# A change to a kernel

A Trainium2 kernel in raw Bass. Each change is traced through the code before it is run; then its result is given, and at the end why.

## The inputs

From the reference program:

~~~python
kernel_name = 'mk_prb_d2_jaxref_r8_79d5a0'
~~~

The reference program's inputs, by name, type and shape:

~~~text
L0_attn_hidden_states: float32 [1, 1024, 512]
L0_attn_Wq: float32 [512, 512]
L0_attn_Wkv: float32 [512, 32]
L0_attn_Wo: float32 [512, 512]
L0_ffn_qweight: int32 [8, 512, 16]
L0_ffn_lut4: float32 [512, 16]
L0_ffn_lut8: float32 [512, 256]
L0_ffn_bias: float32 [512]
L1_attn_wq: float32 [4096, 512]
L1_attn_wk: float32 [1024, 512]
L1_attn_wv: float32 [1024, 512]
L1_attn_wo: float32 [512, 4096]
L1_ffn_gate_w: float32 [1376, 512]
L1_ffn_up_w: float32 [1376, 512]
L1_ffn_down_w: float32 [512, 1376]
L1_ffn_gate_a: float32 [16, 512]
L1_ffn_gate_b: float32 [1376, 16]
L1_ffn_up_a: float32 [16, 512]
L1_ffn_up_b: float32 [1376, 16]
L1_ffn_down_a: float32 [16, 1376]
L1_ffn_down_b: float32 [512, 16]
~~~

## The kernel

This version passes the check below. Parts that the changes do not touch are left out, as marked.

~~~python
from contextlib import ExitStack
import concourse.bass as bass
from concourse import mybir
ALU = mybir.AluOpType
ACT = mybir.ActivationFunctionType
AX = mybir.AxisListType
F32 = mybir.dt.float32
F32R = mybir.dt.float32r
BF16 = mybir.dt.bfloat16
I32 = mybir.dt.int32
P = 128
# ... lines 12 to 17 stand in the diff
K_ROWS, T_ROWS, AUX = 121, 124, 112
QPARTS = (0, 1, 0, 1, 0, 1, 2)
KPARTS = (0, 0, 1, 1, 2, 2, 0)
PT0 = 4
CODES_AT = (1, 1, 2, 2, 2, 2, 1, 5)
# ... lines 23 to 38 left out
def products(pe, out, left, right, first, last):
    (lh, ll), (rh, rl) = left, right
    pe.matmul(out, lh, rh, start=first, stop=False)
    pe.matmul(out, lh, rl, start=False, stop=False)
    return pe.matmul(out, ll, rh, start=False, stop=last)
def build(nc, a):
    ctx = ExitStack()
    with ctx:
        def sb(name, shape, dt):
            return ctx.enter_context(nc.sbuf_tensor(name, shape, dt))
        keep = {
            "resid": sb("resid", [P, ST, D], F32),
            "xth": sb("xth", [P, DT, S], F32R),
            "xtl": sb("xtl", [P, DT, S], F32R),
            "identf": sb("identf", [P, P], F32),
# ... lines 54 to 62 left out
class Norm:
    def __init__(self, nc, ctx, keep, name, xn, bank):
        def sb(n, shape, dt=F32):
            return ctx.enter_context(nc.sbuf_tensor(name + n, shape, dt))
        def sem(n):
            return ctx.enter_context(nc.semaphore(name + n))
        self.x, self.xn, self.bank = keep["resid"], xn, bank
        self.xth, self.xtl, self.identf = keep["xth"], keep["xtl"], keep["identf"]
        self.stats, self.mv = keep["stats"], sb("mv", [P, ST, 2])
        self.veps, self.sd, self.r = sb("veps", [P, ST]), sb("sd", [P, ST]), sb("r", [P, ST])
        self.t, self.rstd = sb("t", [P, ST]), self.r
        self.step = sem("norm_step")
# ... lines 75 to 81 stand in the diff
                arrived(dve, st)
                n = step.inc(nc.vector.bn_stats(self.stats[:, st, :], self.x[:, st, :]))
        for st in range(ST):
            if arrived:
                dve.wait_ge(self.step, st + 1)
# ... lines 87 to 92 stand in the diff
        n = step.inc(nc.vector.tensor_tensor(self.t[:], self.r[:], self.r[:], ALU.mult))
        dve.wait_ge(self.step, n)
        n = step.inc(nc.vector.tensor_tensor(self.t[:], self.t[:], self.veps[:], ALU.mult))
        dve.wait_ge(self.step, n)
        n = step.inc(nc.vector.tensor_scalar(self.t[:], self.t[:], -0.5, 1.5, ALU.mult, ALU.add))
        dve.wait_ge(self.step, n)
        n = step.inc(nc.vector.tensor_tensor(self.rstd[:], self.r[:], self.t[:], ALU.mult))
        dve.wait_ge(self.step, n)
        def low(st):
            dve.wait_ge(self.turned, st + 1)
            dve.wait_ge(self.high_ready, st + 1)
            nc.vector.tensor_tensor(self.xtl[:, :, st * P:(st + 1) * P], self.bank(st).rearrange("p (c s) -> p c s", c=DT),
                                    self.xth[:, :, st * P:(st + 1) * P].bitcast(F32), ALU.subtract).then_inc(self.low_ready, 1)
        for st in range(ST):
            nc.vector.tensor_scalar(self.xn[:, st, :], self.x[:, st, :], self.mv[:, st, 0:1], self.rstd[:, st:st + 1],
                                    ALU.subtract, ALU.mult).then_inc(self.xn_ready, 1)
            if st >= 2:
# ... lines 110 to 117 stand in the diff
            last.then_inc(self.turned, 1)
    def scalar_sqrt(self, nc, act):
        act.wait_ge(self.veps_ready, 1)
        nc.scalar.activation(self.sd[:], self.veps[:], ACT.Sqrt).then_inc(self.sd_ready, 1)
    def scalar_high(self, nc, act):
        for st in range(ST):
            act.wait_ge(self.turned, st + 1)
            nc.scalar.activation(self.xth[:, :, st * P:(st + 1) * P], self.bank(st).rearrange("p (c s) -> p c s", c=DT),
                                 ACT.Copy).then_inc(self.high_ready, 1)
# ... lines 127 to 136 left out
def layer0(nc, a, keep):
    ctx = ExitStack()
    with ctx:
        def sb(name, shape, dt=F32):
            return ctx.enter_context(nc.sbuf_tensor(name, shape, dt))
        def sem(name):
            return ctx.enter_context(nc.semaphore(name))
        resid, xth, xtl = keep["resid"], keep["xth"], keep["xtl"]
        identf, identb, masku = keep["identf"], keep["identb"], keep["masku"]
        ps = ctx.enter_context(nc.psum_tensor("ps0", [P, 8, 512], F32))
        def bank(b):
            return ps[:, b % 8, :]
        xn = sb("xn0", [P, ST, D])
        bits = xn[:, 0:DT, :].rearrange("p c n -> p (c n)").bitcast(I32)
        woraw = xn[:, DT:2 * DT, :]
        norm = Norm(nc, ctx, keep, "l0_", xn, bank)
# ... lines 153 to 171 left out
        with ExitStack() as early:
            def sbe(name, shape, dt=F32):
                return early.enter_context(nc.sbuf_tensor(name, shape, dt))
            wkv = sbe("wkv", [P, DT, 2 * HD0])
            vrows = sbe("vrows", [P, S])
            wkh, wkl = sbe("wkh", [P, DT, P], F32R), sbe("wkl", [P, DT, P], F32R)
            rest = sbe("rest", [P, 2, BLK])
            parts_sb = [sbe(f"part{i}", [P, 2, S], BF16) for i in range(3)]
            sel = sbe("sel", [P, 8, 3, AUX], BF16)
        with ExitStack() as late:
            def sbl(name, shape, dt=F32):
                return late.enter_context(nc.sbuf_tensor(name, shape, dt))
            woh, wol = sbl("woh", [P, DT, D], F32R), sbl("wol", [P, DT, D], F32R)
            atth, attl = sbl("atth", [P, 2, DT, P], F32R), sbl("attl", [P, 2, DT, P], F32R)
# ... lines 186 to 192 left out
        x_in = [sem(f"x_in{i}") for i in range(4)]
        const_in, wkv_in, wq_in, wo_in = sem("const_in"), sem("wkv_in"), sem("wq_in"), sem("wo_in")
        aux_in, qw_in, lut_in, bias_in = sem("aux_in"), sem("qw_in"), sem("lut_in"), sem("bias_in")
        esq_ready, mask_ready = sem("esq_ready"), sem("mask_ready")
        wk_high, wk_low, wq_high, wq_low, wo_high, wo_low = (sem(n) for n in ("wk_high", "wk_low", "wq_high", "wq_low", "wo_high", "wo_low"))
# ... lines 198 to 209 left out
        wl_turned, wl_high, wl_low = sem("wl_turned"), sem("wl_high"), sem("wl_low")
        att_turned, att_high, att_low = sem("att_turned"), sem("att_high"), sem("att_low")
        o_ps, y_ps, xb_ready, t_ready, x1_ready = (sem(n) for n in ("o_ps", "y_ps", "xb_ready", "t_ready", "x1_ready"))
# ... lines 213 to 233 left out
        def place_bank(i):
            return ps[0:AUX, (7, 0, 1, 2)[i % 4], :]
# ... lines 236 to 263 left out
        def _(sp):
            for i in range(4):
                sp.dma_start(resid[:, 2 * i:2 * i + 2, :], a["x"].rearrange("(t p) d -> p t d", p=P)[:, 2 * i:2 * i + 2, :]).then_inc(x_in[i], 16)
            sp.dma_start(identf[:], a["identf"]).then_inc(const_in, 16)
            sp.dma_start(identb[:], a["identb"]).then_inc(const_in, 16)
            sp.dma_start(masku[:], a["masku"]).then_inc(const_in, 16)
            sp.dma_start(wkv[:], a["wkv0"].rearrange("(c p) n -> p c n", p=P)).then_inc(wkv_in, 16)
# ... lines 271 to 274 left out
            sp.dma_start(qstack[AUX:K_ROWS, :, :], a["qaux"]).then_inc(aux_in, 16)
            sp.dma_start(kstack[AUX:T_ROWS, :], a["kaux"]).then_inc(aux_in, 16)
            sp.dma_start(biasb[:], a["bias"].partition_broadcast(P)).then_inc(bias_in, 16)
            sp.wait_ge(norm.turned, ST)
# ... lines 279 to 284 left out
                for i in range(3):
                    sp.dma_start(qstack[K_ROWS + i:K_ROWS + i + 1, :, t * P:(t + 1) * P], mrows[:, i, :]).then_inc(m_rows, 16)
            sp.wait_ge(head_done, HG0 * ST + 1)
            sp.dma_start(luth, a["lut8"].rearrange("(c p) k -> p c k", p=P)).then_inc(luth_in, 16)
            sp.wait_ge(luth_in, 16)
# ... lines 290 to 298 stand in the diff
                                    (xth[:, c, b * BLK:(b + 1) * BLK], xtl[:, c, b * BLK:(b + 1) * BLK]), c == 0, c == DT - 1)
                last.then_inc(k_ps, 1)
            pe.wait_ge(wq_low, DT)
            def project_q(qt):
                for n in (NB * qt, NB * qt + 1):
# ... lines 304 to 306 left out
                    for c in range(DT):
                        last = products(pe, q_bank(n), (wqh[:, c, qt * P:(qt + 1) * P], wql[:, c, qt * P:(qt + 1) * P]),
                                        (xth[:, c, b * BLK:(b + 1) * BLK], xtl[:, c, b * BLK:(b + 1) * BLK]), c == 0, c == DT - 1)
# ... lines 310 to 328 left out
            for st in range(ST):
                pe.wait_ge(v_rows, st // (ST // NB) + 1)
                last = nc.tensor.transpose(ps[:, 2, st * 32:(st + 1) * 32], vrows[96:128, st * P:(st + 1) * P], identf[96:128, 96:128])
# ... lines 332 to 339 left out
            nc.tensor.transpose(ps[0:1, 4, 0:P], maskf[:], identf[:]).then_inc(any_turned, 1)
# ... lines 341 to 352 left out
            def m_turn(t):
# ... lines 354 to 357 left out
                nc.tensor.transpose(ps[0:H0, TURNB, 0:P], negm[:, t % 2, :], identf[:]).then_inc(m_turned, 1)
            def t_scores(t, hg, kt, odd):
# ... lines 360 to 369 left out
                if kt == t:
                    last = pe.matmul(out, masku[:],
                                     identb[:].unsqueeze(1).to_broadcast([P, 4, P]), start=False, stop=True)
# ... lines 373 to 411 left out
            def turn(t, hg):
# ... lines 413 to 417 left out
                nc.tensor.transpose(ps[:, TURNB, 0:P], acc_sb[:], identf[:]).then_inc(acc_turned, 1)
# ... lines 419 to 431 left out
            for t in range(ST):
                groups(pe, t, unit_group)
            turn(ST, 0)
            pe.wait_ge(wl_step, 1 + CODES_L * HG0)
            for ot in range(DT):
# ... lines 437 to 464 stand in the diff
            with pe.If(some > 0):
                pe.wait_ge(rare_w, 1)
                for ot in range(DT):
                    for c in range(DT):
                        last = nc.tensor.transpose(ps[:, c, ot * P:(ot + 1) * P], wl[:, ot, c * P:(c + 1) * P], identf[:])
                last.then_inc(rare_turned, 1)
                pe.wait_ge(rare_split, 2 * DT)
                for t in range(ST):
                    if t >= 2:
                        pe.wait_ge(rare_used, 2 * t - 2)
                    for c in range(DT):
                        last = products(pe, ps[:, 6 + t % 2, :], (xth[:, c, t * P:(t + 1) * P], xtl[:, c, t * P:(t + 1) * P]),
                                        (wlh[:, c, :], wll[:, c, :]), c == 0, c == DT - 1)
# ... lines 478 to 492 stand in the diff
                    act.wait_ge(esq_ready, st)
                nc.scalar.activation(rest[:, 0, :], xn[:, st, :], ACT.Square, accum_out=esq[:, st:st + 1]).then_inc(esq_ready, 1)
            act.wait_ge(esq_ready, ST)
            nc.scalar.activation(enorm[:], esq[:], ACT.Sqrt).then_inc(esq_ready, 1)
            def two_parts(src, scale, n, out0, out1):
                nc.scalar.activation(out0, src, ACT.Copy, scale=scale).then_inc(kq_part[0], 1)
                act.wait_ge(kq_rest, n + 1)
                nc.scalar.activation(out1, rest[:, n % 2, :], ACT.Copy).then_inc(kq_part[1], 1)
            for b in range(NB):
                act.wait_ge(k_ps, b + 1)
                cols = slice(b * BLK, (b + 1) * BLK)
                nc.scalar.activation(vrows[96:128, cols], ps[96:128, b, :], ACT.Copy).then_inc(v_rows, 1)
                two_parts(bank(b), 1.0, b, parts_sb[0][:, 0, cols], parts_sb[1][:, 0, cols])
            def q_parts(qt):
                for n in (NB * qt, NB * qt + 1):
# ... lines 508 to 510 left out
                    two_parts(q_bank(n), HD0 ** -0.5, NB + n, parts_sb[0][:, (qt + 1) % 2, cols], parts_sb[1][:, (qt + 1) % 2, cols])
# ... lines 512 to 514 left out
            nc.scalar.activation(vaug[:, :, 0:HD0], ps[:, 2, 0:ST * 32].rearrange("p (t d) -> p t d", t=ST)[:, :, HD0:32],
                                 ACT.Copy).then_inc(v_ready, 1)
            for qt in range(4):
                if qt < 3:
                    q_parts(qt + 1)
                for h in range(8):
                    i = QT_PLACES * qt + NB * h
                    act.wait_ge(place_filled, i + 1)
                    nc.scalar.activation(qstack[0:AUX, 8 * qt + h, 0:BLK], place_bank(i), ACT.Copy).then_inc(placed[0], 1)
# ... lines 524 to 530 left out
            def unit_group(t, hg, odd, following):
# ... lines 532 to 541 left out
                nc.scalar.activation(acc_sb[:], ps[:, ACCB, 0:P], ACT.Copy).then_inc(acc_copied, 1)
# ... lines 543 to 547 left out
            for t in range(ST):
                groups(act, t, unit_group)
                if t == 1:
                    act.wait_ge(wo_in, 16)
                    for c in range(DT):
                        nc.scalar.activation(woh[:, c, :], woraw[:, c, :], ACT.Copy).then_inc(wo_high, 1)
            act.wait_ge(wl_turned, 1)
            for c in range(DT):
                nc.scalar.activation(wlh[:, c, :], bank(c), ACT.Copy).then_inc(wl_high, 1)
            for t in range(ST):
# ... lines 558 to 564 stand in the diff
            nc.vector.memset(vaug[:], 0.0).then_inc(v_init, 1)
# ... lines 566 to 577 stand in the diff
                    dve.wait_ge(kq_part[2], n - 1)
                nc.vector.scalar_tensor_tensor(out=rest[:, n % 2, :], in0=src, scalar=scale, in1=part0,
                                               op0=ALU.mult, op1=ALU.subtract).then_inc(kq_rest, 1)
                dve.wait_ge(kq_rest, n + 1)
                dve.wait_ge(kq_part[1], n + 1)
                nc.vector.tensor_tensor(part2, rest[:, n % 2, :], part1, ALU.subtract).then_inc(kq_part[2], 1)
# ... lines 584 to 587 left out
            def add_plane(level):
# ... lines 589 to 591 left out
                else:
                    nc.vector.scalar_tensor_tensor(out=idx[:], in0=bits, scalar=float(1 << level),
                                                   in1=idx[:], op0=ALU.mult, op1=ALU.add).then_inc(idx_step, 1)
                dve.wait_ge(idx_step, level + 1)
            dve.wait_ge(qw_in, 16)
            dve.wait_ge(norm.turned, ST)
# ... lines 598 to 600 left out
            for b in range(NB):
                dve.wait_ge(k_ps, b + 1)
                cols = slice(b * BLK, (b + 1) * BLK)
                parts(bank(b), 1.0, b, *(part[:, 0, cols] for part in parts_sb))
# ... lines 605 to 610 left out
            for t in range(ST - 1):
                nc.vector.tensor_copy(kstack[0:AUX, tri(t):tri(t + 1)], kstack[0:AUX, whole:whole + (t + 1) * P]).then_inc(k_placed, 1)
            def q_parts(qt):
                for n in (NB * qt, NB * qt + 1):
# ... lines 615 to 617 left out
                    parts(q_bank(n), HD0 ** -0.5, NB + n, *(part[:, (qt + 1) % 2, cols] for part in parts_sb))
            q_parts(0)
            for qt in range(4):
                if qt < 3:
                    q_parts(qt + 1)
                for h in range(8):
                    i = QT_PLACES * qt + NB * h + 1
                    dve.wait_ge(place_filled, i + 1)
                    nc.vector.tensor_copy(qstack[0:AUX, 8 * qt + h, BLK:S], place_bank(i)).then_inc(placed[1], 1)
# ... lines 627 to 661 left out
            def split_max(t):
# ... lines 663 to 668 left out
                nc.vector.tensor_tensor(mrest, src, mrows[:, 0, :], ALU.subtract).then_inc(any_step, 1)
# ... lines 670 to 672 left out
                nc.vector.tensor_tensor(mrows[:, 2, :], mrest, mrows[:, 1, :], ALU.subtract).then_inc(m_split, 1)
            def normalise(t, hg):
# ... lines 675 to 677 left out
                nc.vector.reciprocal(rden[:], src[:, :, HD0]).then_inc(norm_step, 1)
                dve.wait_ge(norm_step, u + 1)
                if isinstance(hg, int) and hg == 0:
                    dst = xn[:, t - 1, (H0 - 4) * HD0:H0 * HD0]
                else:
                    dst = xn[:, t, bass.ds(hg * 64 - 64, 64)]
                nc.vector.tensor_tensor(dst.rearrange("p (h d) -> p h d", h=4), src[:, :, 0:HD0],
                                        rden[:].unsqueeze(2).to_broadcast([P, 4, HD0]), ALU.mult).then_inc(head_done, 1)
# ... lines 686 to 702 left out
            for t in range(ST):
                if t == DT:
                    dve.wait_ge(wo_low, DT)
# ... lines 706 to 712 left out
            for c in range(DT):
                dve.wait_ge(wl_high, c + 1)
                nc.vector.tensor_tensor(wll[:, c, :], bank(c), wlh[:, c, :].bitcast(F32), ALU.subtract).then_inc(wl_low, 1)
            def next_stats(t):
                dve.wait_ge(x1_ready, t + 1)
                nc.vector.bn_stats(keep["stats"][:, t, :], resid[:, t, :])
            for t in range(ST):
                dve.wait_ge(att_turned, t + 1)
# ... lines 721 to 733 stand in the diff
            some = dve.value_load(flag[0:1, 0:1], min_val=0, max_val=1)
            with dve.If(some > 0):
                step = Count(rare_step)
                dve.wait_ge(luth_in, 16)
                dve.wait_ge(x1_ready, ST)
                def chained(ins):
                    dve.wait_ge(rare_step, step.inc(ins))
                for level in range(NPLANE):
# ... lines 742 to 747 left out
                    else:
                        chained(nc.vector.scalar_tensor_tensor(out=ridx[:], in0=rbits[:], scalar=float(1 << level),
                                                               in1=ridx[:], op0=ALU.mult, op1=ALU.add))
                chained(nc.vector.memset(wl[:], 0.0))
                base, per = step.n, 2 * DT + 1
                with dve.Fori(0, CODES_H) as c:
                    for ot in range(DT):
# ... lines 755 to 757 left out
                        nc.vector.tensor_tensor(wl[:, ot, :], wl[:, ot, :], rhot[:], ALU.add).then_inc(rare_step, 1)
                        dve.wait_ge(rare_step, c * per + (base + 2 * ot + 2))
                    nc.vector.tensor_scalar(ridx[:], ridx[:], -1.0, None, ALU.add).then_inc(rare_step, 1)
# ... lines 761 to 763 left out
                for c in range(DT):
                    nc.vector.tensor_copy(wlh[:, c, :], bank(c)).then_inc(rare_split, 1)
                    dve.wait_ge(rare_split, 2 * c + 1)
                    nc.vector.tensor_tensor(wll[:, c, :], bank(c), wlh[:, c, :].bitcast(F32), ALU.subtract).then_inc(rare_split, 1)
                for t in range(ST):
# ... lines 769 to 771 left out
                    nc.vector.tensor_tensor(rsum[:], ps[:, 6 + t % 2, :], xn[:, t, :], ALU.add).then_inc(rare_used, 1)
                    dve.wait_ge(rare_used, 2 * t + 1)
                    dve.wait_ge(x1_ready, ST)
                    nc.vector.copy_predicated(resid[:, t, :], masks[:, t:t + 1].to_broadcast([P, D]), rsum[:]).then_inc(rare_used, 1)
# ... lines 776 to 779 left out
        def _(pool):
            for c in range(DT):
                pool.wait_ge(wq_high, c + 1)
                nc.gpsimd.tensor_tensor(wql[:, c, :], wl[:, c, :], wqh[:, c, :].bitcast(F32), ALU.subtract).then_inc(wq_low, 1)
# ... lines 784 to 786 left out
            for st in range(ST):
                pool.wait_ge(norm.xn_ready, st + 1)
                nc.gpsimd.tensor_tensor(resid[:, st, :], resid[:, st, :], biasb[:], ALU.add).then_inc(xb_ready, 1)
            def codes(t, hg):
                n = CODES_AT[t]
                for i in range(n):
# ... lines 793 to 798 left out
                    nc.gpsimd.tensor_tensor(flat[:, part], flat[:, part], onehot[:, i % 2, :], ALU.add).then_inc(wl_step, 1)
            for t in range(ST):
# ... lines 801 to 804 left out
                if t == 2:
                    for c in range(DT):
                        pool.wait_ge(wo_high, c + 1)
                        nc.gpsimd.tensor_tensor(wol[:, c, :], woraw[:, c, :], woh[:, c, :].bitcast(F32), ALU.subtract).then_inc(wo_low, 1)
# ... lines 809 to 811 left out
PT_RING, W_RING, RAW_RING = 4, 3, 2
# ... lines 813 to 869 left out
def layer1(nc, a, keep):
    ctx = ExitStack()
    with ctx:
        def sb(name, shape, dt=F32):
            return ctx.enter_context(nc.sbuf_tensor(name, shape, dt))
        def sem(name):
            return ctx.enter_context(nc.semaphore(name))
        resid, xth, xtl = keep["resid"], keep["xth"], keep["xtl"]
        identf, identb, masku = keep["identf"], keep["identb"], keep["masku"]
        ps = ctx.enter_context(nc.psum_tensor("ps1", [P, 8, 512], F32))
        def bank(b):
            return ps[:, b % 8, :]
# ... lines 882 to 887 left out
        raw = sb("raw", [P, RAW_RING, BLK])
        cos, sin = (keep["raw"][:, 2 * i:2 * i + 2, :].rearrange("p b c -> p (b c)") for i in range(2))
        kscale, tscale = sb("kscale", [P, P]), sb("tscale", [P, P])
        negm, rowsum, rinv = sb("negm1", [P, NHEADS]), sb("rowsum", [P, NHEADS]), sb("rinv", [P, NHEADS])
        norm = Norm(nc, ctx, keep, "l1_", None, bank)
        with ExitStack() as early:
            norm.xn = early.enter_context(nc.sbuf_tensor("xn1", [P, ST, D], F32))
        with ExitStack() as late:
            def sbl(name, shape, dt=F32):
                return late.enter_context(nc.sbuf_tensor(name, shape, dt))
# ... lines 898 to 902 left out
        const_in = sem("c1_in")
        raw_in = [sem(f"raw_in{i}") for i in range(RAW_RING)]
# ... lines 905 to 909 left out
        bank_filled, high_ready, low_ready, av_unit = sem("bank_filled"), sem("bk_high"), sem("bk_low"), sem("av_unit")
# ... lines 911 to 952 left out
            return g * SPLIT_GROUP + (SPLIT_FIRST + place_of(g).split[s])
        def free_probabilities(eng, n, g):
            j = n // 2
            if j >= 4:
                u = max(i for i, (jj, _) in enumerate(UNITS) if jj == j - 4)
# ... lines 958 to 972 stand in the diff
            def group(g, chunks):
                for k in range(chunks):
                    sp.wait_ge(w_split, g * CHUNKS + (NCHUNK + k - RAW_RING + 1))
                    if k < G1:
                        load(NCHUNK + k, g, k)
# ... lines 978 to 990 left out
            sp.dma_start(araw[:, 2 * DT:2 * DT + FT - 1, :], a["down_a"][0:(FT - 1) * P, :].rearrange("(c p) r -> p c r", p=P)).then_inc(next_in[2], 16)
            sp.dma_start(araw[0:FLAST, 2 * DT + FT - 1, :], a["down_a"][(FT - 1) * P:FH, :]).then_inc(next_in[2], 16)
            sp.wait_ge(next_in[0], 48)
            sp.wait_ge(next_in[1], 48)
# ... lines 995 to 1007 stand in the diff
                    pe.wait_ge(rope_read, g * 10 + (f - 3))
                elif f < 8:
                    pe.wait_ge(vt_ready, g * 2 + (f - 5))
                else:
# ... lines 1012 to 1014 left out
                for d in range(DT):
                    w = (wh[:, c % W_RING, d * P:(d + 1) * P], wl[:, c % W_RING, d * P:(d + 1) * P])
                    last = products(pe, bank(f % 4), w, (xth[:, d, b * BLK:(b + 1) * BLK], xtl[:, d, b * BLK:(b + 1) * BLK]),
                                    d == 0, d == DT - 1)
                last.then_inc(proj_filled, 1)
            def qk(n, g):
# ... lines 1021 to 1032 left out
                for c0 in range(0, width, BLK):
                    w = max(2 * P, min(BLK, width - c0))
                    k = (k0h[:, 0:w], k0l[:, 0:w]) if t == 0 else (kth[:, c0:c0 + w], ktl[:, c0:c0 + w])
                    products(pe, out[:, c0:c0 + w], q, k, True, c0 + BLK < width)
                pe.matmul(out[:, t * P:(t + 1) * P], identb[:], masku[:], start=False, stop=True).then_inc(qk_filled, 1)
            def bank_free(s, g):
# ... lines 1039 to 1045 left out
                else:
                    pe.wait_ge(low_ready, g * SPLIT_GROUP + (SPLIT_FIRST + place_more.split[past] + 1 - (0 if i >= 2 else SPLIT_GROUP)))
            def turn(u, g):
# ... lines 1049 to 1053 left out
                for kk in range(k, min(k + 2, t + 1)):
                    for i in range(2):
                        last = nc.tensor.transpose(ps[:, b, (2 * (kk - k) + i) * P:(2 * (kk - k) + i + 1) * P],
                                                   pbuf(2 * j + i)[:, kk * P:(kk + 1) * P], identf[:])
                last.then_inc(bank_filled, 1)
            def av(u, g):
# ... lines 1060 to 1063 left out
                pe.wait_ge(low_ready, split_count(("turn", u), g) + 1)
                for kk in range(k, min(k + 2, t + 1)):
                    c = 2 * P * (kk - k)
                    last = products(pe, ps[:, 6 + j % 2, 0:2 * P], (vh[:, kk, :], vl[:, kk, :]),
                                    (ptnh[:, u % PT_RING, c:c + 2 * P], ptnl[:, u % PT_RING, c:c + 2 * P]), kk == 0, kk == t)
                last.then_inc(av_unit, 1)
            def out(o, g):
# ... lines 1071 to 1075 left out
                for h in range(G1):
                    last = products(pe, bank(b), (oth[:, ab, h, :], otl[:, ab, h, :]), (woh[:, h, :], wol[:, h, :]), h == 0, h == G1 - 1)
                last.then_inc(bank_filled, 1)
            def vturn(v, g):
# ... lines 1080 to 1082 left out
                for i in range(4):
                    last = nc.tensor.transpose(ps[:, b, i * P:(i + 1) * P], vt[:, v, i * P:(i + 1) * P], identf[:])
# ... lines 1085 to 1104 left out
        def _(act):
            norm.scalar_sqrt(nc, act)
            norm.scalar_high(nc, act)
            def step(s, g):
                kind, i = s
                if kind == "proj" and i in (2, 3):
                    gg = g + 1
                    act.wait_ge(proj_filled, gg * NFILL + (i + 1))
                    nc.scalar.activation(vt[:, i - 2, :], bank(i), ACT.Copy).then_inc(vt_ready, 1)
                elif kind in ("turn", "vturn"):
                    act.wait_ge(bank_filled, fill_count(s, g) + 1)
                    if kind == "turn":
# ... lines 1117 to 1121 left out
                        nc.scalar.activation(ptnh[:, i % PT_RING, 0:w], ps[:, b, 0:w], ACT.Copy).then_inc(high_ready, 1)
                    else:
# ... lines 1124 to 1126 left out
                        nc.scalar.activation(vh[:, 4 * i:4 * i + 4, :], bank(b).rearrange("p (t d) -> p t d", t=4),
                                             ACT.Copy).then_inc(high_ready, 1)
                elif kind == "av":
                    j, k = UNITS[i]
                    t, p = PAIRS[j]
                    if k + 2 > t:
# ... lines 1133 to 1135 left out
                        nc.scalar.activation(oth[:, ab, 2 * p:2 * p + 2, :], ps[:, 6 + j % 2, 0:2 * P].rearrange("p (h q) -> p h q", h=2),
                                             ACT.Copy).then_inc(o_high, 1)
# ... lines 1138 to 1150 left out
        def _(dve):
# ... lines 1152 to 1156 left out
            norm.vector(nc, dve, None)
            dve.wait_ge(norm.xn_ready, ST)
            dve.wait_ge(const_in, 64)
            def rope(f, g):
# ... lines 1161 to 1167 left out
                src = bank(f % 4)
                nc.vector.scalar_tensor_tensor(out=rota[:, r % 2, :], in0=src, scalar=c, in1=cos[:, cols], op0=ALU.mult, op1=ALU.mult)
                nc.vector.scalar_tensor_tensor(out=rotb[0:64, r % 2, :], in0=src[64:128, :], scalar=c, in1=sin[64:128, cols],
                                               op0=ALU.mult, op1=ALU.mult)
                nc.vector.scalar_tensor_tensor(out=rotb[64:128, r % 2, :], in0=src[0:64, :], scalar=c, in1=sin[0:64, cols],
                                               op0=ALU.mult, op1=ALU.mult).then_inc(rope_read, 1)
                dve.wait_ge(rope_read, gg * 10 + (r + 1))
                nc.vector.tensor_tensor(rota[:, r % 2, :], rota[:, r % 2, :], rotb[:, r % 2, :], ALU.add).then_inc(rotated_ready, 1)
            def step(s, g):
# ... lines 1177 to 1179 left out
                elif kind in ("qk", "qknext"):
# ... lines 1181 to 1185 left out
                    else:
                        free_probabilities(dve, i, gg)
                        nc.vector.tensor_tensor(pbuf(i), qk_banks(i)[:, 0:P], tscale[:], ALU.mult).then_inc(max_step, 1)
                        dve.wait_ge(max_step, gg * 4 + FIRST_TILE.index(i) + 1)
                        nc.vector.tensor_reduce(negm[:, i:i + 1], pbuf(i), AX.X, ALU.max, negate=True).then_inc(max_ready, 1)
                elif kind in ("turn", "vturn"):
                    dve.wait_ge(high_ready, split_count(s, g) + 1)
                    if kind == "turn":
# ... lines 1194 to 1196 left out
                        nc.vector.tensor_tensor(ptnl[:, i % PT_RING, 0:w], ps[:, b, 0:w], ptnh[:, i % PT_RING, 0:w].bitcast(F32),
                                                ALU.subtract).then_inc(low_ready, 1)
                    else:
                        b = bank_of(s, g)
                        nc.vector.tensor_tensor(vl[:, 4 * i:4 * i + 4, :], bank(b).rearrange("p (t d) -> p t d", t=4),
                                                vh[:, 4 * i:4 * i + 4, :].bitcast(F32), ALU.subtract).then_inc(low_ready, 1)
                elif kind == "av":
                    j, k = UNITS[i]
                    t, p = PAIRS[j]
                    if k + 2 > t:
                        dve.wait_ge(o_high, g * NPAIR + (j + 1))
                        ab = j % 2
                        nc.vector.tensor_tensor(otl[:, ab, 2 * p:2 * p + 2, :], ps[:, 6 + j % 2, 0:2 * P].rearrange("p (h q) -> p h q", h=2),
                                                oth[:, ab, 2 * p:2 * p + 2, :].bitcast(F32), ALU.subtract).then_inc(o_low, 1)
                elif kind == "out":
# ... lines 1212 to 1214 left out
                    nc.vector.tensor_tensor(resid[:, t, :], ps[:, bank_of(s, g), :], resid[:, t, :], ALU.add).then_inc(y_added, 1)
# ... lines 1216 to 1223 left out
        def _(pool):
            def split(src, high, low, n):
                pool.sem_inc(waited, 1)
                nc.gpsimd.tensor_scalar(high, src, 1.0, 1.0, ALU.mult, ALU.mult).then_inc(w_high, 1)
                pool.wait_ge(w_high, n)
                nc.gpsimd.tensor_tensor(low, src, high.bitcast(F32), ALU.subtract).then_inc(w_split, 1)
# ... lines 1230 to 1235 stand in the diff
                def chained(ins, n):
                    ins.then_inc(rot_step, 1)
                    pool.wait_ge(rot_step, gg * ROT_STEPS + (base + n))
                cols = slice(f % NB * BLK, (f % NB + 1) * BLK)
                if r == 0:
                    pool.sem_inc(waited, 1)
                    chained(nc.gpsimd.tensor_scalar(k0h[:, 0:P], sums[:, 0:P], 1.0, 1.0, ALU.mult, ALU.mult), 1)
                    chained(nc.gpsimd.tensor_tensor(k0l[:, 0:P], sums[:, 0:P], k0h[:, 0:P].bitcast(F32), ALU.subtract), 2)
                    chained(nc.gpsimd.tensor_tensor(sums[:, 0:P], sums[:, 0:P], kscale[:], ALU.mult), 3)
# ... lines 1245 to 1247 left out
                nc.gpsimd.tensor_tensor(low, sums, high.bitcast(F32), ALU.subtract).then_inc(kq_ready, 1)
            def step(s, g):
                kind, i = s
                gg = g + 1
                if kind == "w":
                    pool.wait_ge(raw_in[i % RAW_RING], gg * (8 * CHUNKS) + 16 * (i // RAW_RING + 1))
# ... lines 1254 to 1257 left out
                    split(raw[:, i % RAW_RING, :], wh[:, i % W_RING, :], wl[:, i % W_RING, :], gg * CHUNKS + (i + 1))
                elif kind == "wo":
                    k = NCHUNK + i
                    pool.wait_ge(raw_in[k % RAW_RING], g * (8 * CHUNKS) + 16 * (k // RAW_RING + 1))
                    pool.wait_ge(y_added, g * NTOK + 1)
                    split(raw[:, k % RAW_RING, :], woh[:, i, :], wol[:, i, :], g * CHUNKS + (k + 1))
                elif kind == "proj" and i not in (2, 3):
                    rotated(i, gg)
            def late_step(s, g):
                kind, n = s
                if kind in ("qk", "qknext") and n % 2 == 1:
                    gg = g + 1 if kind == "qknext" else g
                    pool.wait_ge(rinv_ready, gg * NPAIR + (n // 2 + 1))
# ... lines 1271 to 1277 stand in the diff
    k = 3 * par + which
    if which < 2:
        name = "gate" if which == 0 else "up"
        src = a[name + "_last"] if n < P else a[name + "_main"][j]
        sp.dma_start(raw[:, k, 0:DT * n], src).then_inc(arrived, 16)
    else:
        src = a["down_main"][j] if n == P else a["down_last"]
        sp.dma_start(raw[0:n, k, :], src).then_inc(arrived, 16)
def gated(nc, a, keep):
    ctx = ExitStack()
    with ctx:
        def sb(name, shape, dt=F32):
            return ctx.enter_context(nc.sbuf_tensor(name, shape, dt))
        def sem(name):
            return ctx.enter_context(nc.semaphore(name))
        resid, xth, xtl = keep["resid"], keep["xth"], keep["xtl"]
        ps = ctx.enter_context(nc.psum_tensor("ps2", [P, 8, 512], F32))
# ... lines 1295 to 1327 left out
        def _(sp):
# ... lines 1329 to 1341 left out
            for t in range(ST):
                sp.wait_ge(added, ST * (FT - 1) + t + 2)
                sp.dma_start(a["out"].rearrange("(t p) d -> p t d", p=P)[:, t, :], resid[:, t, :]).then_inc(out_done, 16)
            sp.wait_ge(out_done, 16 * ST)
        @block.tensor
        def _(pe):
            pe.sem_inc(down_filled, 1)
            pe.wait_ge(a_low, 1)
            for g in range(2):
                for b in range(NB):
                    for d in range(DT):
                        last = products(pe, ps[0:RROWS, 4 + 2 * g + b, :], (ah[:, g * DT + d, :], al[:, g * DT + d, :]),
                                        (xth[:, d, b * BLK:(b + 1) * BLK], xtl[:, d, b * BLK:(b + 1) * BLK]), d == 0, d == DT - 1)
                    last.then_inc(xa_filled, 1)
            def gate_up(j, par):
                n = rows(j)
                for b in range(NB):
                    if not (isinstance(j, int) and j == 0):
                        pe.wait_ge(hid_made, j * 2 + (b - 1))
                    for which in range(2):
# ... lines 1362 to 1367 left out
                        for d in range(DT):
                            products(pe, out, (w3h[:, d, :], w3l[:, d, :]),
                                     (xth[:, d, b * BLK:(b + 1) * BLK], xtl[:, d, b * BLK:(b + 1) * BLK]), d == 0, False)
# ... lines 1371 to 1375 left out
            def hidden_a(j, par):
                n = rows(j)
                pe.wait_ge(hid_low, 2 * j + 2)
                for b in range(NB):
# ... lines 1380 to 1384 left out
                    last = products(pe, ps[0:RROWS, 6 + b, :], l, r, start, lastj)
                    if lastj:
                        last.then_inc(ha_filled, 1)
            def down(j, par):
# ... lines 1389 to 1393 left out
                for t in range(ST):
# ... lines 1395 to 1397 left out
                    last = products(pe, out, (hidh[0:n, par, t * P:(t + 1) * P], hidl[0:n, par, t * P:(t + 1) * P]),
# ... lines 1399 to 1402 left out
            def start():
                gate_up(0, 0)
                pe.wait_ge(zero_ready, 1)
                for b in range(NB):
                    pe.matmul(ps[0:RROWS, 6 + b, :], zero[:, 0:RROWS], zero[:, 0:1].to_broadcast([P, BLK]), start=True, stop=False)
# ... lines 1408 to 1414 left out
        def _(act):
            for g in range(2):
                for b in range(NB):
                    act.wait_ge(xa_filled, 2 * g + b + 1)
                    nc.scalar.activation(xa[:, g, b * BLK:(b + 1) * BLK], ps[0:RROWS, 4 + 2 * g + b, :], ACT.Copy).then_inc(xa_high, 1)
            def low_rank(j, par):
# ... lines 1421 to 1424 left out
                nc.scalar.activation(bnow[:, par, :, 0:n], bs[:, 0:2 * FH].bitcast(F32).rearrange("p (w n) -> p w n", w=2)[:, :, cols],
                                     ACT.Copy).then_inc(now_ready, 1)
                tile = slice(2 * DT + j, 2 * DT + j + 1) if isinstance(j, int) else bass.ds(2 * DT + j, 1)
                nc.scalar.activation(anow[:, par, :, :].unsqueeze(2), asplit[:, :, tile, :].bitcast(F32), ACT.Copy).then_inc(now_ready, 1)
            def hidden(j, par):
# ... lines 1430 to 1433 left out
                for b in range(NB):
# ... lines 1435 to 1437 left out
                    nc.scalar.activation(hidh[0:n, par, b * BLK:(b + 1) * BLK], hid[0:n, b, :], ACT.Copy).then_inc(hid_high, 1)
# ... lines 1439 to 1447 left out
            for b in range(NB):
                act.wait_ge(ha_filled, b + 1)
                nc.scalar.activation(ha[:, b * BLK:(b + 1) * BLK], ps[0:RROWS, 6 + b, :], ACT.Copy).then_inc(ha_high, 1)
        @block.vector
        def _(dve):
            dve.sem_inc(added, 1)
            def split_a(c0, c1):
                rep = araw[:, c0:c1, :].unsqueeze(2).to_broadcast([P, c1 - c0, RROWS // RANK, RANK])
# ... lines 1456 to 1458 left out
                nc.vector.tensor_tensor(low, rep, high.bitcast(F32), ALU.subtract).then_inc(a_low, 1)
# ... lines 1460 to 1466 left out
            nc.vector.tensor_tensor(bs[RS:2 * RS, :], braw[RS:2 * RS, :], bs[RS:2 * RS, :].bitcast(F32), ALU.subtract).then_inc(b_ready, 1)
            for g in range(2):
                for b in range(NB):
                    dve.wait_ge(xa_high, 2 * g + b + 1)
                    part = xa[2 * RS:RROWS, g, b * BLK:(b + 1) * BLK]
                    nc.vector.tensor_tensor(part, ps[2 * RS:RROWS, 4 + 2 * g + b, :], part.bitcast(F32), ALU.subtract).then_inc(xa_ready, 1)
# ... lines 1473 to 1479 left out
            def body(j, par):
                if not (isinstance(j, int) and j == FT - 1):
                    hidden(j + 1)
                else:
                    for b in range(NB):
                        dve.wait_ge(ha_high, b + 1)
                        part = ha[2 * RS:RROWS, b * BLK:(b + 1) * BLK]
                        nc.vector.tensor_tensor(part, ps[2 * RS:RROWS, 6 + b, :], part.bitcast(F32), ALU.subtract).then_inc(ha_ready, 1)
                dve.wait_ge(added, ST * j + 1)
                for t in range(ST):
                    dve.wait_ge(down_filled, ST * j + (t + 2))
                    nc.vector.tensor_tensor(resid[:, t, :], ps[:, 4 + t % 2, :], resid[:, t, :], ALU.add).then_inc(added, 1)
            walk(dve, lambda: hidden(0), body)
        @block.gpsimd
        def _(pool):
            def split(j, par, which):
# ... lines 1496 to 1510 left out
                nc.gpsimd.tensor_tensor(low, src, high.bitcast(F32), ALU.subtract).then_inc(w_split, 1)
            def hidden(j, par):
                n = rows(j)
                for b in range(NB):
                    pool.wait_ge(hid_high, 2 * j + (b + 1))
                    cols = slice(b * BLK, (b + 1) * BLK)
                    nc.gpsimd.tensor_tensor(hidl[0:n, par, cols], hid[0:n, b, :], hidh[0:n, par, cols].bitcast(F32), ALU.subtract).then_inc(hid_low, 1)
# ... lines 1518 to 1530 left out
def _constants():
# ... lines 1532 to 1543 left out
    qaux = np.zeros((K_ROWS - AUX, H0, S), bf)
# ... lines 1545 to 1549 left out
    kaux = np.zeros((T_ROWS - AUX, tri(ST)), bf)
# ... lines 1551 to 1555 left out
    sel = np.zeros((P, 8, 3, AUX), bf)
    for m in range(AUX):
        for h in range(8):
            sel[HD0 * h + m % HD0, h, QPARTS[m // HD0], m] = 1.0
    inv_freq = (1.0 / 10000.0 ** (np.arange(0, HD1, 2, dtype=np.float32) / np.float32(HD1))).astype(np.float32)
    angle = np.arange(S, dtype=np.float32)[None, :] * np.concatenate([inv_freq, inv_freq])[:, None]
    cos, sin = np.cos(angle).astype(np.float32), np.sin(angle).astype(np.float32)
    sin[HD1 // 2:] *= -1.0
    pos = np.arange(P)
    key_scale = np.where(pos < 35, 0.5, np.where(pos < 35 + 72, 1.5, 1.0)).astype(np.float32)
    kscale = np.tile(key_scale[None, :], (P, 1))
    tscale = np.where(pos[:, None] >= 35 + 72, key_scale[None, :], 1.0).astype(np.float32)
    return {"cos": cos, "sin": sin, "kscale": kscale, "tscale": tscale, "identf": ident, "identb": ident.astype(bf), "masku": masku.astype(bf), "sel": sel, "qaux": qaux, "kaux": kaux}
# ... lines 1569 to 1603 left out
~~~

## The check

Each version is built for the chip and then run in the instruction-level simulator with its race detector on. The run must end, and the outputs must be finite and agree with the reference within bounds. A version can fail by a data race, a semaphore race, a deadlock, NaN or inf, wrong values, a read of memory that it has not written, or a refusal by the build. The simulator fills memory that was never written with NaN and refuses most reads of bytes that still belong to an earlier tile.

## Change 1, to the kernel above

~~~diff
--- before.py
+++ after.py
@@ -12,6 +12,7 @@
 S, D = 1024, 512
 ST, DT, BLK = S // P, D // P, 512
 NB = S // BLK
+EARLY = 6
 EPS = 1e-5
 H0, HD0 = 32, 16
 HG0 = H0 // 4
@@ -75,7 +76,7 @@
         self.veps_ready, self.sd_ready = sem("veps_ready"), sem("sd_ready")
         self.xn_ready, self.turned = sem("xn_ready"), sem("turned")
         self.high_ready, self.low_ready = sem("high_ready"), sem("low_ready")
-    def vector(self, nc, dve, arrived):
+    def vector(self, nc, dve, arrived, meanwhile=lambda: None):
         step = Count(self.step)
         for st in range(ST):
             if arrived:
@@ -87,6 +88,7 @@
             n = step.inc(nc.vector.bn_aggr(self.mv[:, st, :], self.stats[:, st, :]))
         dve.wait_ge(self.step, n)
         nc.vector.tensor_scalar(self.veps[:], self.mv[:, :, 1], EPS, None, ALU.add).then_inc(self.veps_ready, 1)
+        meanwhile()
         dve.wait_ge(self.sd_ready, 1)
         n = step.inc(nc.vector.reciprocal(self.r[:], self.sd[:]))
         dve.wait_ge(self.step, n)
@@ -110,8 +112,8 @@
                 low(st - 2)
         low(ST - 2)
         low(ST - 1)
-    def tensor(self, nc, pe):
-        for st in range(ST):
+    def tensor(self, nc, pe, tiles):
+        for st in tiles:
             pe.wait_ge(self.xn_ready, st + 1)
             for c in range(DT):
                 last = nc.tensor.transpose(self.bank(st)[:, c * P:(c + 1) * P], self.xn[:, st, c * P:(c + 1) * P], self.identf[:])
@@ -290,9 +292,11 @@
         @block.tensor
         def _(pe):
             pe.wait_ge(const_in, 48)
-            norm.tensor(nc, pe)
+            norm.tensor(nc, pe, range(EARLY))
             pe.wait_ge(wk_low, 2)
             for b in range(NB):
+                if b == 1:
+                    norm.tensor(nc, pe, range(EARLY, ST))
                 pe.wait_ge(norm.low_ready, ST // NB * (b + 1))
                 for c in range(DT):
                     last = products(pe, bank(b), (wkh[:, c, :], wkl[:, c, :]),
@@ -437,28 +441,29 @@
                 for c in range(DT):
                     last = nc.tensor.transpose(ps[:, c, ot * P:(ot + 1) * P], wl[:, ot, c * P:(c + 1) * P], identf[:])
             last.then_inc(wl_turned, 1)
-            pe.wait_ge(wo_low, DT)
-            pe.wait_ge(wl_low, DT)
             def turn_att(t):
                 pe.wait_ge(head_done, HG0 * ST + 1)
                 if t >= 2:
                     pe.wait_ge(att_low, t - 1)
                 for c in range(DT):
-                    last = nc.tensor.transpose(ps[:, t % 2, c * P:(c + 1) * P], xn[:, t, c * P:(c + 1) * P], identf[:])
+                    last = nc.tensor.transpose(ps[:, 6 + t % 2, c * P:(c + 1) * P], xn[:, t, c * P:(c + 1) * P], identf[:])
                 last.then_inc(att_turned, 1)
             turn_att(0)
             for t in range(ST):
                 if t >= 2:
                     pe.wait_ge(x1_ready, t - 1)
                 for c in range(DT):
-                    last = products(pe, ps[:, 2 + t % 2, :], (xth[:, c, t * P:(t + 1) * P], xtl[:, c, t * P:(t + 1) * P]),
+                    if t == 0:
+                        pe.wait_ge(wl_low, c + 1)
+                    last = products(pe, ps[:, 4 + t % 2, :], (xth[:, c, t * P:(t + 1) * P], xtl[:, c, t * P:(t + 1) * P]),
                                     (wlh[:, c, :], wll[:, c, :]), c == 0, c == DT - 1)
                 last.then_inc(y_ps, 1)
                 if t + 1 < ST:
                     turn_att(t + 1)
                 pe.wait_ge(att_low, t + 1)
+                pe.wait_ge(wo_low, DT)
                 for c in range(DT):
-                    last = products(pe, ps[:, 4 + t % 2, :], (atth[:, t % 2, c, :], attl[:, t % 2, c, :]),
+                    last = products(pe, ps[:, 2 + t % 2, :], (atth[:, t % 2, c, :], attl[:, t % 2, c, :]),
                                     (woh[:, c, :], wol[:, c, :]), c == 0, c == DT - 1)
                 last.then_inc(o_ps, 1)
             some = pe.value_load(flag[0:1, 0:1], min_val=0, max_val=1)
@@ -478,15 +483,15 @@
                     last.then_inc(rare_y, 1)
         @block.scalar
         def _(act):
-            norm.scalar_sqrt(nc, act)
             act.wait_ge(wkv_in, 16)
             nc.scalar.activation(wkh[:, :, 0:AUX].rearrange("p c (r d) -> p c r d", r=7),
                                  wkv[:, :, 0:HD0].unsqueeze(2).to_broadcast([P, DT, 7, HD0]), ACT.Copy).then_inc(wk_high, 1)
             nc.scalar.activation(wkh[:, :, AUX:P], wkv[:, :, HD0:2 * HD0], ACT.Copy).then_inc(wk_high, 1)
+            norm.scalar_sqrt(nc, act)
+            norm.scalar_high(nc, act)
             act.wait_ge(wq_in, 16)
             for c in range(DT):
                 nc.scalar.activation(wqh[:, c, :], wl[:, c, :], ACT.Copy).then_inc(wq_high, 1)
-            norm.scalar_high(nc, act)
             for st in range(ST):
                 act.wait_ge(norm.xn_ready, st + 1)
                 if st:
@@ -558,7 +563,7 @@
                 act.wait_ge(att_turned, t + 1)
                 if t >= 2:
                     act.wait_ge(o_ps, t - 1)
-                nc.scalar.activation(atth[:, t % 2, :, :], bank(t % 2).rearrange("p (c s) -> p c s", c=DT), ACT.Copy).then_inc(att_high, 1)
+                nc.scalar.activation(atth[:, t % 2, :, :], bank(6 + t % 2).rearrange("p (c s) -> p c s", c=DT), ACT.Copy).then_inc(att_high, 1)
         @block.vector
         def _(dve):
             dve.sem_inc(head_done, 1)
@@ -566,12 +571,13 @@
             dve.wait_ge(v_init, 1)
             nc.vector.memset(vaug[:, :, HD0:HD0 + 1], 1.0).then_inc(v_init, 1)
             nc.vector.memset(credit[:, 0:1], 0.0).then_inc(m_free, MCREDIT)
-            norm.vector(nc, dve, lambda e, st: e.wait_ge(x_in[st // 2], 16))
-            dve.wait_ge(wk_high, 2)
-            nc.vector.tensor_tensor(wkl[:, :, 0:AUX].rearrange("p c (r d) -> p c r d", r=7),
-                                    wkv[:, :, 0:HD0].unsqueeze(2).to_broadcast([P, DT, 7, HD0]),
-                                    wkh[:, :, 0:AUX].bitcast(F32).rearrange("p c (r d) -> p c r d", r=7), ALU.subtract).then_inc(wk_low, 1)
-            nc.vector.tensor_tensor(wkl[:, :, AUX:P], wkv[:, :, HD0:2 * HD0], wkh[:, :, AUX:P].bitcast(F32), ALU.subtract).then_inc(wk_low, 1)
+            def split_wkv():
+                dve.wait_ge(wk_high, 2)
+                nc.vector.tensor_tensor(wkl[:, :, 0:AUX].rearrange("p c (r d) -> p c r d", r=7),
+                                        wkv[:, :, 0:HD0].unsqueeze(2).to_broadcast([P, DT, 7, HD0]),
+                                        wkh[:, :, 0:AUX].bitcast(F32).rearrange("p c (r d) -> p c r d", r=7), ALU.subtract).then_inc(wk_low, 1)
+                nc.vector.tensor_tensor(wkl[:, :, AUX:P], wkv[:, :, HD0:2 * HD0], wkh[:, :, AUX:P].bitcast(F32), ALU.subtract).then_inc(wk_low, 1)
+            norm.vector(nc, dve, lambda e, st: e.wait_ge(x_in[st // 2], 16), split_wkv)
             def parts(src, scale, n, part0, part1, part2):
                 dve.wait_ge(kq_part[0], n + 1)
                 if n >= 2:
@@ -721,13 +727,13 @@
                 dve.wait_ge(att_high, t + 1)
                 if t >= 2:
                     dve.wait_ge(o_ps, t - 1)
-                nc.vector.tensor_tensor(attl[:, t % 2, :, :], bank(t % 2).rearrange("p (c s) -> p c s", c=DT),
+                nc.vector.tensor_tensor(attl[:, t % 2, :, :], bank(6 + t % 2).rearrange("p (c s) -> p c s", c=DT),
                                         atth[:, t % 2, :, :].bitcast(F32), ALU.subtract).then_inc(att_low, 1)
                 dve.wait_ge(o_ps, t + 1)
-                nc.vector.tensor_tensor(xn[:, t, :], ps[:, 4 + t % 2, :], resid[:, t, :], ALU.add).then_inc(t_ready, 1)
+                nc.vector.tensor_tensor(xn[:, t, :], ps[:, 2 + t % 2, :], resid[:, t, :], ALU.add).then_inc(t_ready, 1)
                 dve.wait_ge(t_ready, t + 1)
                 dve.wait_ge(y_ps, t + 1)
-                nc.vector.tensor_tensor(resid[:, t, :], ps[:, 2 + t % 2, :], xn[:, t, :], ALU.add).then_inc(x1_ready, 1)
+                nc.vector.tensor_tensor(resid[:, t, :], ps[:, 4 + t % 2, :], xn[:, t, :], ALU.add).then_inc(x1_ready, 1)
                 if t:
                     next_stats(t - 1)
             next_stats(ST - 1)
@@ -958,15 +964,16 @@
                 eng.wait_ge(bank_filled, fill_count(("turn", u), g) + 1)
         @block.sync
         def _(sp):
-            sp.dma_start(cos, a["cos"]).then_inc(const_in, 16)
-            sp.dma_start(sin, a["sin"]).then_inc(const_in, 16)
-            sp.dma_start(kscale[:], a["kscale"]).then_inc(const_in, 16)
-            sp.dma_start(tscale[:], a["tscale"]).then_inc(const_in, 16)
             def load(c, g, k):
                 r = k % RAW_RING
                 src = a["w1"][g, c] if c < NCHUNK else a["wo1"][g, c - NCHUNK]
                 sp.dma_start(raw[:, r, :], src).then_inc(raw_in[r], 16)
             for c in range(NCHUNK):
+                if c == RAW_RING:
+                    sp.dma_start(cos, a["cos"]).then_inc(const_in, 16)
+                    sp.dma_start(sin, a["sin"]).then_inc(const_in, 16)
+                    sp.dma_start(kscale[:], a["kscale"]).then_inc(const_in, 16)
+                    sp.dma_start(tscale[:], a["tscale"]).then_inc(const_in, 16)
                 if c >= RAW_RING:
                     sp.wait_ge(w_split, c - RAW_RING + 1)
                 load(c, 0, c)
@@ -995,13 +1002,16 @@
             sp.wait_ge(next_in[2], 64)
         @block.tensor
         def _(pe):
-            norm.tensor(nc, pe)
+            norm.tensor(nc, pe, range(EARLY))
             def proj(f, g):
                 c, b = divmod(f, NB)
+                if isinstance(g, int) and g == 0 and f == 1:
+                    norm.tensor(nc, pe, range(EARLY, ST))
+                    pe.wait_ge(norm.low_ready, ST)
                 if f < 4:
                     if isinstance(g, int) and g == 0:
                         if f == 0:
-                            pe.wait_ge(norm.low_ready, ST)
+                            pe.wait_ge(norm.low_ready, ST // NB)
                     else:
                         pe.wait_ge(exp_ready, g * NHEADS)
                 elif f < 6:
@@ -1230,6 +1240,8 @@
             def rotated(f, gg):
                 r = f if f < 2 else f - 2
                 base = 0 if r == 0 else 4 + (r - 1)
+                if r == 0:
+                    pool.wait_ge(const_in, 64)
                 pool.wait_ge(rotated_ready, gg * 10 + (r + 1))
                 pool.wait_ge(qk_filled, gg * NHEADS)
                 sums = rota[:, r % 2, :]
@@ -1271,7 +1283,6 @@
                     pool.sem_inc(waited, 1)
                     nc.gpsimd.tensor_scalar(pbuf(n - 1), pbuf(n - 1), rinv[:, n - 1:n], 1.0, ALU.mult, ALU.mult)
                     nc.gpsimd.tensor_scalar(pbuf(n), pbuf(n), rinv[:, n:n + 1], 1.0, ALU.mult, ALU.mult).then_inc(p_ready, 1)
-            pool.wait_ge(const_in, 64)
             pool.wait_ge(k0_init, 2)
             walk(pool, step, 2, late_step)
 def load_chunk(sp, a, raw, j, par, which, n, arrived):
~~~

### Trace

1. Hunks in order.
 - Constant `EARLY = 6`.
 - `Norm.vector` gains `meanwhile`, called after `veps_ready` is incremented.
 - `Norm.tensor` takes `tiles`.
 - Layer 0 PE: tiles 0-5 first, then the k projection b=0, then tiles 6-7 (banks 6, 7), then b=1.
 - Layer 0 tail PE: attention turns move from banks 0/1 to 6/7, y from 2/3 to 4/5, o from 4/5 to 2/3. The `wl_low` wait becomes one per c, and `wo_low` moves to just before o.
 - ACT: `wkh` copies, then sqrt, then `scalar_high`, then `wqh`. `atth` reads banks 6/7.
 - DVE: `split_wkv` runs as `meanwhile`; tail banks are renamed.
 - Layer 1 SP: four constant DMAs move behind the first two `raw` loads.
 - Layer 1 PE: tiles 0-5, proj 0, tiles 6-7, proj 1.
 - Pool: the `const_in` wait moves into `rotated` at r == 0.

2. Signatures. `norm.vector(nc, dve, None)` in layer 1 keeps the default no-op. All printed `norm.tensor` calls pass a range: `range(6)` or `range(6, 8)`. The printed gated PE block calls no norm.

3. Does the `meanwhile` call break the step counts? `split_wkv` increments only `wk_low`. The wait `dve.wait_ge(self.step, n)` for bn_aggr precedes the veps write, and the next `step.inc` is the reciprocal after `sd_ready`. The count n is undisturbed.

4. Can DVE and ACT wait on each other there? DVE stops in `split_wkv` for `wk_high` 2. ACT's first work is now `act.wait_ge(wkv_in, 16)` and the two `wkh` copies, which need no DVE result. The wkv DMA is issued after x, identf, identb and masku with no printed wait before it. ACT then runs sqrt on `veps_ready`, already incremented by DVE. With the old ACT order it would also have moved, since `veps_ready` precedes `meanwhile`. No cycle exists.

5. Does the split of tiles in layer 0 deadlock?
 - DVE's loop writes xn(st) and, from st=2, runs `low(st - 2)`, which waits `turned` st-1 and `high_ready` st-1. PE turns tiles 0-5 with xn_ready 1..6, so `turned` reaches 6.
 - ACT, now directly in `scalar_high`, serves 0-5. DVE reaches low(3) at st=5, giving `low_ready` 4, and low(5) at st=7, giving 6, then blocks in low(6) on `turned` 7.
 - PE has `wk_low` 2 from step 4, passes `low_ready` >= 4*(0+1) = 4, computes b=0, turns tiles 6 and 7 (`turned` 7, 8), then waits `low_ready` 8. DVE and ACT supply it.
 - The b=0 matmuls need no other engine, so the chain moves.

6. Is bank 0 safe for k at b=0? It held tile 0. `low_ready` 4 follows low(0), which follows `high_ready` 1, so both readers finished. The operands are xth/xtl columns 0:512, tiles 0-3, which the same 4 covers. Meanwhile ACT and DVE read banks 4 and 5 at most, because tiles 6-7 are not yet turned. A PSUM collision, by the Trainium skill's PSUM page, needs the same bank and quadrant; bank 0 is not shared. At b=1, bank 1 and columns 512:1024 wait for all eight.

7. Does ACT's later `wqh` block? `pe.wait_ge(wq_low, DT)` stands after both k products, thus after `turned` 8, so `scalar_high` can finish and `wqh` run. Pool waits `wq_high`, as before. The `rest` scratch is still written by Square before `two_parts` increments `kq_part[0]`, on which DVE's `parts` waits. SP and DVE waits on `norm.turned, ST` still mean that all of xn was read by PE.

8. Tail of layer 0: can the first turn into bank 6 hit live data? TURNB and ACCB values are in lines left out. `turn_att` waits `head_done` 65 = 8*8+1; DVE increments 1 initially plus one per normalise of 64 units. The last normalise reads the last turned accumulator, itself copied by ACT from ACCB and turned by PE. Whichever bank these names denote, they are drained, and scores were consumed ahead of the accumulators. Banks 4 and 5 come after the same PE wait.

9. The `wl_low` removal: wl transposes sit in banks 0-3. turn_att(0) no longer writes banks 0/1, so ACT `wlh` and DVE `wll` may run beside it. y(0) goes to bank 4; each c waits `wl_low` c+1, which follows `wl_high` c+1, so both operand halves of chunk c are written. o(0) writes bank 2 only after c=3 waited `wl_low` 4, so banks 0-3 are read out. `wo_low` 4 precedes every o, the only reader of `woh/wol`.

10. Ring trips:
 - t=2: y in bank 4 waits `x1_ready` 1, i.e. x1(0) has read bank 4. o(2) in bank 2 was read by the t_ready(0) add, which DVE waited on before x1(0).
 - turn_att(2) to bank 6 waits `att_low` 1, behind `att_high` 1, so both readers of tile 0 are done.
 - t=7: y in bank 5 waits `x1_ready` 6, o in bank 3, turn in bank 7 waits `att_low` 6; all match.
 - DVE's names agree: attl from 6+t%2, xn add from 2+t%2, resid add from 4+t%2. Sum unchanged.

11. Rare branch: its transposes use banks 0-3 after `rare_w`, while its DVE side first waits `x1_ready` 8, which covers o in 2/3. Its y uses banks 6/7, whose last attl precedes o(7) and x1(7). The branch stays ordered.

12. Layer 1 constants. With `RAW_RING` 2, c==2 issues the four DMAs before the `w_split` wait. NCHUNK's value is not printed, but `rope` and `proj` run f past 8 with c = f//2, so chunks exceed 2. The total on `const_in` remains 64. DVE waits 64 before rope reads cos and sin; Pool's printed constant read is `kscale` inside r == 0, after the new wait. Pool's weight splits read no constant, and their reads of raw are guarded by `raw_in`. In later trips the wait is already met.

13. Layer 1 split. proj(0) waits `low_ready` 4 and fills bank 0; before f=1, tiles 6-7 go to banks 6/7 and PE waits 8. f=2 (b=0) and f=3 come after that. Could `late` tensors, sharing space with xn1, be written before tiles 6-7 are read? DVE's rope follows `norm.vector`, whose low(7) waits `turned` 8; ACT's vt copies follow `scalar_high`; Pool's rotations wait on DVE. Which tensors are late is left out, but the first weight loads and splits never depended on the norm, so their order against xn did not change. proj(0) needs only Pool's first splits, which wait on no norm result: no cycle.

14. Weighing: no fault appeared in any step. The riskiest new access is the attention turn into banks 6/7, closed by `pe.wait_ge(head_done, HG0 * ST + 1)` and for later trips `pe.wait_ge(att_low, t - 1)`; o over the wl banks is closed by `pe.wait_ge(wl_low, c + 1)`. The forecast is a pass, with residual risk in unprinted lines.

Verdict before the run: it passes the check (chance of passing: 87 in 100).

### Result

The version passed the check.

## Why change 1 passed

A near version failed with a data race:

~~~text
PsumBankConflict: PSUM bank conflict (core 0): PE WRITE(ps0) and the earlier Activation READ(ps0) both use PSUM bank 2, partitions 0-31, and nothing orders them: the earlier instruction is Activation instruction #438 and engine PE is only synchronized with Activation instructions through #436.
Prior Instruction I-6128 : ACT Activation out=[dt.float32r@wqh_set+1024:[[2048, 128], [1, 512]]] in=[dt.float32@ps0_set+1024:[[4096, 128], [1, 512]], 0, 1, 0] func=ActivationFunctionType.Copy  update:S[wl_high]++1
[cut]
~~~

From that version to this one:

~~~diff
--- before.py
+++ after.py
@@ -456,5 +456,5 @@
                     if t == 0:
                         pe.wait_ge(wl_low, c + 1)
-                    last = products(pe, ps[:, 2 + t % 2, :], (xth[:, c, t * P:(t + 1) * P], xtl[:, c, t * P:(t + 1) * P]),
+                    last = products(pe, ps[:, 4 + t % 2, :], (xth[:, c, t * P:(t + 1) * P], xtl[:, c, t * P:(t + 1) * P]),
                                     (wlh[:, c, :], wll[:, c, :]), c == 0, c == DT - 1)
                 last.then_inc(y_ps, 1)
@@ -464,5 +464,5 @@
                 pe.wait_ge(wo_low, DT)
                 for c in range(DT):
-                    last = products(pe, ps[:, 4 + t % 2, :], (atth[:, t % 2, c, :], attl[:, t % 2, c, :]),
+                    last = products(pe, ps[:, 2 + t % 2, :], (atth[:, t % 2, c, :], attl[:, t % 2, c, :]),
                                     (woh[:, c, :], wol[:, c, :]), c == 0, c == DT - 1)
                 last.then_inc(o_ps, 1)
@@ -731,8 +731,8 @@
                                         atth[:, t % 2, :, :].bitcast(F32), ALU.subtract).then_inc(att_low, 1)
                 dve.wait_ge(o_ps, t + 1)
-                nc.vector.tensor_tensor(xn[:, t, :], ps[:, 4 + t % 2, :], resid[:, t, :], ALU.add).then_inc(t_ready, 1)
+                nc.vector.tensor_tensor(xn[:, t, :], ps[:, 2 + t % 2, :], resid[:, t, :], ALU.add).then_inc(t_ready, 1)
                 dve.wait_ge(t_ready, t + 1)
                 dve.wait_ge(y_ps, t + 1)
-                nc.vector.tensor_tensor(resid[:, t, :], ps[:, 2 + t % 2, :], xn[:, t, :], ALU.add).then_inc(x1_ready, 1)
+                nc.vector.tensor_tensor(resid[:, t, :], ps[:, 4 + t % 2, :], xn[:, t, :], ALU.add).then_inc(x1_ready, 1)
                 if t:
                     next_stats(t - 1)
~~~

The near version broke in the tail of layer 0. The change replaces the old wait for all of `wl_low` by `pe.wait_ge(wl_low, c + 1)` inside the first y product. While chunk c=0 runs, ACT may still be executing `nc.scalar.activation(wlh[:, c, :], bank(c), ACT.Copy)` for c=1 to 3 and DVE the matching `wll` subtraction, so banks 1, 2 and 3 are still being read.

The near version wrote that product to `ps[:, 2 + t % 2, :]`, bank 2 at t=0. Its message names exactly this: PE writes bank 2, and the earlier ACT read of ps0+1024 (512-word banks, so bank 2) updates `wl_high`. PE is synchronized only through #436 and the read is #438, which fits `wl_low` 1 covering c=0 and #438 being c=2.

The passing version writes y to `ps[:, 4 + t % 2, :]`, away from the banks being read. The o product takes bank 2 only after the t=0 loop has waited `wl_low` 4. Each `wl_low` follows its `wl_high`, so all readers of banks 0 to 3 are done. DVE's two adds read the swapped banks to match. The deciding rule, that two engines on one bank need an order, is the message's, and the Trainium skill's PSUM page agrees.

The trace in hindsight. The forecast was right. Step 9 decided it: y(0) goes to bank 4, and o(0) reaches bank 2 after `wl_low` 4. The near run shows that very pair failing when the banks are exchanged.

Step 13 is false in "proj(0) needs only Pool's first splits, which wait on no norm result": proj(0) also runs `pe.wait_ge(norm.low_ready, ST // NB)`, which is 4. There is still no cycle, because tiles 0-5 are turned first and DVE reaches `low(3)` at st=5. Step 9 is also false where it calls o the only reader of `woh/wol`: Pool's subtraction that writes `wol` reads `woh` too. That read belongs to the instruction that increments `wo_low`, so the order it claims still holds.

Step 8 had to argue without the left-out TURNB and ACCB values, step 12 without the value of NCHUNK, step 13 without the list of late tensors. The pass shows no race reported there in the simulator; it settles nothing about a chip, not run.

To carry over. When one wait for all chunks is split into a wait per chunk, check which PSUM banks the later chunks' readers still hold, and that the first matmul output lies outside them.
